# Attention scores rewritten from split float32r query/key parts to plain fp32 operands, with evacuation work and score PSUM layout redistributed

A Trainium2 kernel in raw Bass, reviewed for correctness before it was run.

## The reference

~~~python
import numpy as np
import jax
import jax.numpy as jnp
def _softmax(x, axis=-1):
    return jax.nn.softmax(x, axis=axis)
def _gelu(x):
    return jax.nn.gelu(x, approximate=True)
def _silu(x):
    return jax.nn.silu(x)
def _sigmoid(x):
    return jax.nn.sigmoid(x)
def _layernorm(x, axis=-1, eps=1e-05):
    m = jnp.mean(x, axis=axis, keepdims=True)
    v = jnp.var(x, axis=axis, keepdims=True)
    return (x - m) / jnp.sqrt(v + eps)
def _scatter_add(tgt, idx, src, axis=0):
    return tgt.at[idx].add(src)
def _segment_sum(src, seg, n):
    return jax.ops.segment_sum(src, seg, n)
kernel_name = 'mk_flamingo_gated_d1_seqx_r4_2e12b6'
def setup_inputs(seed: int=0):
    np.random.seed(seed)
    _w = jnp.asarray
    def _rec_inputs():
        import jax
        import jax.numpy as jnp
        _rk = jax.random.key(seed)
        x = -0.0002928 + 1 * jax.random.normal(jax.random.fold_in(_rk, 1), (2, 512, 256), jnp.float32)
        _lenS = 512 - jax.random.randint(jax.random.fold_in(_rk, 7), (2,), 0, max(1, 512 // 4) + 1, jnp.int32)
        _lenS2 = 1024 - jax.random.randint(jax.random.fold_in(_rk, 8), (2,), 0, max(1, 1024 // 4) + 1, jnp.int32)
        _ctx_1024P = jax.random.normal(jax.random.fold_in(_rk, 11), (2, 16, 256), jnp.float32)
        _ctx_1024c = jax.random.dirichlet(jax.random.fold_in(_rk, 511), 0.3 * jnp.ones((16,), jnp.float32), (2, 1024))
        _ctx_1024t = jnp.einsum('bsk,bkd->bsd', _ctx_1024c, _ctx_1024P)
        _ctx_1024t = _ctx_1024t * jax.lax.rsqrt(jnp.mean(jnp.square(_ctx_1024t)) + 1e-12) * 0.953939
        ctx_1024 = -1.39393e-06 + 0.999914 * (_ctx_1024t + 0.3 * jax.random.normal(jax.random.fold_in(_rk, 611), (2, 1024, 256), jnp.float32))
        _validS = jnp.arange(512)[None, :] < _lenS[:, None]
        _validS2 = jnp.arange(1024)[None, :] < _lenS2[:, None]
        _causal = jnp.tril(jnp.ones((512, 512), dtype=bool))
        mask_BxSxS2_bk1 = jnp.broadcast_to(_validS2[:, None, :], (2, 512, 1024))
        _g = jax.random.normal(jax.random.fold_in(_rk, 9001), (2, 1), jnp.float32)
        _g = jnp.sign(_g) * jnp.maximum(jnp.abs(_g), 1.0) + (_g == 0) * 1.0
        g_xattn = _g[0]
        g_ffn = _g[1]
        return (x, ctx_1024, mask_BxSxS2_bk1, g_xattn, g_ffn)
    x, ctx_1024, mask_BxSxS2_bk1, g_xattn, g_ffn = _rec_inputs()
    def _L0_xattn_setup():
        import jax, jax.numpy as jnp
        import numpy as np
        DIM = 256
        HEADS = 16
        DIM_HEAD = 64
        INNER = HEADS * DIM_HEAD
        B, N = (2, 512)
        key = jax.random.key(seed)
        ks = jax.random.split(key, 8)
        q = jax.random.normal(ks[0], (B, N, DIM), dtype=jnp.float32)
        k = jax.random.normal(ks[1], (B, N, DIM), dtype=jnp.float32)
        v = jax.random.normal(ks[2], (B, N, DIM), dtype=jnp.float32)
        causal = jnp.triu(jnp.ones((N, N), dtype=jnp.bool_), k=1)
        mask = jnp.broadcast_to(causal, (B, N, N))
        s = 0.02
        Wq = jax.random.normal(ks[3], (DIM, INNER), dtype=jnp.float32) * s
        Wk = jax.random.normal(ks[4], (DIM, INNER), dtype=jnp.float32) * s
        Wv = jax.random.normal(ks[5], (DIM, INNER), dtype=jnp.float32) * s
        Wo = jax.random.normal(ks[6], (INNER, DIM), dtype=jnp.float32) * s
        bo = jnp.zeros((DIM,), dtype=jnp.float32)
        return {'q': q, 'k': k, 'v': v, 'mask': mask, 'Wq': Wq, 'Wk': Wk, 'Wv': Wv, 'Wo': Wo, 'bo': bo}
    _L0_xattn_all = _L0_xattn_setup()
    _L0_xattn_in = {k: v for k, v in _L0_xattn_all.items() if k in ('Wq', 'Wk', 'Wv', 'Wo', 'bo')}
    del _L0_xattn_all
    def _L0_ffn_setup():
        import jax, jax.numpy as jnp
        import numpy as np
        H = 256
        I = 256
        E = 8
        key = jax.random.key(seed)
        ks = jax.random.split(key, 8)
        s = 0.02
        x = jax.random.normal(ks[0], (4, 512, H), dtype=jnp.float32)
        Wg = jax.random.normal(ks[1], (H, E), dtype=jnp.float32) * s
        bg = jnp.zeros((E,), dtype=jnp.float32)
        W1 = jax.random.normal(ks[2], (E, H, I), dtype=jnp.float32) * s
        b1 = jnp.zeros((E, I), dtype=jnp.float32)
        W2 = jax.random.normal(ks[3], (E, I, H), dtype=jnp.float32) * s
        b2 = jnp.zeros((E, H), dtype=jnp.float32)
        return {'x': x, 'Wg': Wg, 'bg': bg, 'W1': W1, 'b1': b1, 'W2': W2, 'b2': b2}
    _L0_ffn_all = _L0_ffn_setup()
    _L0_ffn_in = {k: v for k, v in _L0_ffn_all.items() if k in ('Wg', 'bg', 'W1', 'b1', 'W2', 'b2')}
    del _L0_ffn_all
    return {'x': x, 'ctx_1024': ctx_1024, 'mask_BxSxS2_bk1': mask_BxSxS2_bk1, 'g_xattn': g_xattn, 'g_ffn': g_ffn, 'L0_xattn_Wq': _L0_xattn_in['Wq'], 'L0_xattn_Wk': _L0_xattn_in['Wk'], 'L0_xattn_Wv': _L0_xattn_in['Wv'], 'L0_xattn_Wo': _L0_xattn_in['Wo'], 'L0_xattn_bo': _L0_xattn_in['bo'], 'L0_ffn_Wg': _L0_ffn_in['Wg'], 'L0_ffn_bg': _L0_ffn_in['bg'], 'L0_ffn_W1': _L0_ffn_in['W1'], 'L0_ffn_b1': _L0_ffn_in['b1'], 'L0_ffn_W2': _L0_ffn_in['W2'], 'L0_ffn_b2': _L0_ffn_in['b2']}
def reference(x, ctx_1024, mask_BxSxS2_bk1, g_xattn, g_ffn, L0_xattn_Wq, L0_xattn_Wk, L0_xattn_Wv, L0_xattn_Wo, L0_xattn_bo, L0_ffn_Wg, L0_ffn_bg, L0_ffn_W1, L0_ffn_b1, L0_ffn_W2, L0_ffn_b2):
    import jax
    import jax.numpy as jnp
    def _L0_xattn_ref(q, k, v, mask, Wq, Wk, Wv, Wo, bo):
        import jax, jax.numpy as jnp
        import numpy as np
        DIM = 256
        HEADS = 16
        DIM_HEAD = 64
        INNER = HEADS * DIM_HEAD
        B, N = (2, 512)
        h, d = (HEADS, DIM_HEAD)
        scale = d ** (-0.5)
        b, n, _ = q.shape
        def heads_split(x):
            return x.reshape(b, -1, h, d).transpose(0, 2, 1, 3)
        qh = heads_split(q @ Wq)
        kh = heads_split(k @ Wk)
        vh = heads_split(v @ Wv)
        dots = jnp.einsum('bhid,bhjd->bhij', qh, kh) * scale
        mask_value = -jnp.finfo(dots.dtype).max
        dots = jnp.where(mask[:, None, :, :], mask_value, dots)
        attn = jax.nn.softmax(dots, axis=-1)
        out = jnp.einsum('bhij,bhjd->bhid', attn, vh)
        out = out.transpose(0, 2, 1, 3).reshape(b, n, h * d)
        out = out @ Wo + bo
        return out
    def _L0_ffn_ref(x, Wg, bg, W1, b1, W2, b2):
        import jax, jax.numpy as jnp
        import numpy as np
        H = 256
        I = 256
        E = 8
        B, S, Hd = x.shape
        xf = x.reshape(-1, Hd)
        logits = xf @ Wg + bg
        gates = jax.nn.softmax(logits, axis=-1)
        idx = jnp.argmax(gates, axis=-1)
        h = jax.nn.gelu(jnp.einsum('th,ehi->tei', xf, W1) + b1, approximate=False)
        y = jnp.einsum('tei,eih->teh', h, W2) + b2
        out = jnp.take_along_axis(y, idx[:, None, None], axis=1)[:, 0, :]
        return out.reshape(B, S, Hd)
    x = x + jnp.tanh(g_xattn[0]) * _L0_xattn_ref(_layernorm(x, axis=-1), ctx_1024, ctx_1024, mask_BxSxS2_bk1, L0_xattn_Wq, L0_xattn_Wk, L0_xattn_Wv, L0_xattn_Wo, L0_xattn_bo)
    x = x + jnp.tanh(g_ffn[0]) * _L0_ffn_ref(_layernorm(x, axis=-1), L0_ffn_Wg, L0_ffn_bg, L0_ffn_W1, L0_ffn_b1, L0_ffn_W2, L0_ffn_b2)
    return x
_drawn_inputs = setup_inputs
def setup_inputs(seed=0):
    import zlib
    import numpy as np
    out = dict(_drawn_inputs(seed))
    spreads = {'L0_xattn_bo': (0.0, 0.1),
     'L0_ffn_bg': (0.0, 0.1),
     'L0_ffn_b1': (0.0, 0.476),
     'L0_ffn_b2': (0.0, 0.1)}
    factors = {'L0_xattn_Wq': 7.689, 'L0_xattn_Wk': 7.007}
    for name, (base, spread) in spreads.items():
        noise = np.random.default_rng([zlib.crc32(name.encode()), seed]).standard_normal(out[name].shape)
        drawn = base * np.exp(spread * noise) if base else spread * noise
        out[name] = jnp.asarray(drawn.astype(out[name].dtype))
    for name, factor in factors.items():
        out[name] = (out[name] * factor).astype(out[name].dtype)
    return out
~~~

## The kernel before

This version passed the check below.

Parts that the change does not touch are left out, as marked.

~~~python
from contextlib import ExitStack
import math
import concourse.bass as bass
from concourse import mybir
ALU = mybir.AluOpType
ACT = mybir.ActivationFunctionType
AX = mybir.AxisListType
F32 = mybir.dt.float32
BF16 = mybir.dt.bfloat16
I32 = mybir.dt.int32
U8 = mybir.dt.uint8
U16 = mybir.dt.uint16
F32R = mybir.dt.float32r
P = 128
EPS = 1e-5
def flamingo_kernel(nc, x, ctx_in, mask, g_xattn, g_ffn, wq, wk, wv, wo, bo, wg, bg, w1, b1, w2, b2, out):
    B, N, D = x.shape
    S = ctx_in.shape[1]
    INNER = wq.shape[1]
    DH = 64
    H = INNER // DH
    E, _, I = w1.shape
    SCALE = DH ** -0.5
    BIG = 3.3e38
    DC = D // P
    IC = I // P
    QT = N // P
    TT = B * QT
    T = B * N
    CK = 256
    KT = CK // P
    NC = S // CK
    M = INNER // P
    PER = 2 * M
    UNITS = 1 + M // 2 + KT * INNER // 512
    UNITS_ACT = 1 + M // 2 + 2
    UNITS_DVE = M // 2 + 2
    NT = TT + E
    RW = D + 4
    MEAN, VAR, RSTD, TOKEN = D, D + 1, D + 2, D + 3
    NOWHERE = T
    sorted_rows = nc.dram_tensor("sorted_rows", [NT * P, RW], F32, kind="Internal").ap()
    with ExitStack() as stack:
        def sb(name, shape, dt=F32):
            return stack.enter_context(nc.sbuf_tensor(name, shape, dt))
        def sem(name):
            return stack.enter_context(nc.semaphore(name))
# ... lines 48 to 60 left out
        ident = sb("ident", [P, P])
        ident_bf = sb("ident_bf", [P, P], BF16)
        ones = sb("ones", [P, P])
        before = sb("before", [P, P])
# ... lines 65 to 67 left out
        empty_row = sb("empty_row", [P, RW])
        stats = sb("stats", [P, TT, 6])
        std = sb("std", [P, TT])
        eps = sb("eps", [P, 1])
        warm = sb("warm", [P, 1])
        xnT = sb("xnT", [P, DC, T])
        q_parts = sb("q_parts", [P, M, 2, N], F32R)
        rowmin = sb("rowmin", [P, TT, NC])
        fullrow = sb("fullrow", [P, TT])
        chunkmin = sb("chunkmin", [P, B, NC])
        fullb = sb("fullb", [P, B])
        visit_p = sb("visit_p", [P, B, NC])
        visited = sb("visited", [1, NC])
        visit_cmp = sb("visit_cmp", [1, NC + 1, NC])
        visit_cum = sb("visit_cum", [1, NC])
        visit_no = sb("visit_no", [1, NC + 1])
        visit = sb("visit", [1, B * (NC + 2)], I32)
        ctx_sb = sb("ctx_sb", [P, KT, D])
        k_hi = sb("k_hi", [P, M, 2, CK], F32R)
        k_lo = sb("k_lo", [P, M, 2, CK], F32R)
        v_sb = sb("v_sb", [P, KT, INNER])
        maskneg = sb("maskneg", [P, QT, CK], BF16)
        probs = sb("probs", [P, 2, 2, 2, CK])
        pT = sb("pT", [P, 2, 2, KT, CK])
        ctxT = pT[:, 0, 0]
        xn = pT[:].rearrange("p a h k n -> p (a h k n)").rearrange("p (t d) -> p t d", d=D)
        cmax = sb("cmax", [P, 2, 2, 2])
        negm = sb("negm", [P, QT, H])
        lsum = sb("lsum", [P, QT, H])
        r_col = sb("r_col", [P, 2, 2, 2])
        rinv = sb("rinv", [P, 2, 2, 2, DH])
        rinv_b = sb("rinv_b", [P, 2, CK])
        negm_run = sb("negm_run", [P, QT, H])
        l_run = sb("l_run", [P, QT, H])
# ... lines 102 to 114 left out
        routed = [0]
        def over_probs(shape, dt=F32):
            size = math.prod(shape[1:])
            part = routing[0:shape[0], routed[0]:routed[0] + size]
# ... lines 119 to 150 left out
        s_bank = [stack.enter_context(nc.psum_tensor(f"s_bank{i}", [P, 2, 512], F32)) for i in range(2)]
        one_bank = [stack.enter_context(nc.psum_tensor(f"bank{i}", [P, 512], F32)) for i in range(4)]
# ... lines 153 to 197 left out
        attn_done = sem("attn_done")
        state_copied = sem("state_copied")
        s_wo = sem("s_wo")
        s_w1 = sem("s_w1")
        s_w2 = sem("s_w2")
        q_ps = sem("q_ps")
        q_hi_ready = sem("q_hi_ready")
        q_lo_ready = sem("q_lo_ready")
        zeroed = sem("zeroed")
        wo_ready = sem("wo_ready")
        x2_ready = sem("x2_ready")
        xn2_ready = sem("xn2_ready")
        xt2_ps = sem("xt2_ps")
        xt2_sb = sem("xt2_sb")
        logit_ps = sem("logit_ps")
# ... lines 213 to 232 left out
        y_taken = sem("y_taken")
        b2_added = sem("b2_added")
        s_out = sem("s_out")
        def chunk_dst(u):
            if u == 0:
                return ctxT.rearrange("p c k -> p (c k)")
            v = u - 1 - M // 2
            half = INNER // 512
            return v_sb[:, v // half, (v % half) * 512:(v % half + 1) * 512]
        head_rows = [slice(r * DH, (r + 1) * DH) for r in range(2)]
        def k_parts(k, u, rows_of):
            for r in range(2):
                yield (k[head_rows[rows_of[r]], 2 * u - 2:2 * u, r, :],
                       bank[u % 4][head_rows[r], :].rearrange("p (m k) -> p m k", k=CK))
        block = stack.enter_context(nc.Block())
        @block.sync
        def _(sp):
            def load_x(b):
                sp.dma_start(x_sb[:, b * QT:(b + 1) * QT, :],
                             x[b].rearrange("(q p) d -> p q d", p=P)).then_inc(s_x[b], 16)
# ... lines 253 to 267 left out
            for b in range(B):
# ... lines 269 to 272 left out
                with sp.Fori(0, NC) as i:
                    with sp.If(sp.snap(left) > 0):
                        c = sp.snap(chunk, min_val=0, max_val=NC - 1)
                        n = sp.snap(done)
                        sp.wait_ge(proj_ps, n * UNITS + 1)
                        sp.dma_start(ctx_sb[:], ctx_in[b, bass.ds(c * CK, CK), :]
                                     .rearrange("(t p) d -> p t d", p=P)).then_inc(s_ctx, 16)
# ... lines 280 to 285 left out
                if b == 0:
                    sp.dma_start(wo_sb[:], wo.rearrange("(m p) d -> p m d", p=P)).then_inc(s_wo, 16)
                    sp.wait_ge(empty_ready, 2)
                    sp.dma_start(sorted_rows.rearrange("(t p) r -> p t r", p=P),
                                 empty_row[:].unsqueeze(1).broadcast_to([P, NT, RW])).then_inc(s_empty, 16)
            sp.wait_ge(x2_ready, QT)
            sp.dma_start(b2_sb, b2.unsqueeze(0).broadcast_to([P, E, D])).then_inc(s_b2, 16)
            n = sp.snap(done)
            sp.wait_ge(proj_ps, n * UNITS + 1)
            sp.dma_start(w1_sb, w1.rearrange("e (c p) i -> p e c i", p=P)).then_inc(s_w1, 16)
            sp.wait_ge(attn_done, B)
            sp.dma_start(b1_sb, b1.unsqueeze(0).broadcast_to([P, E, I])).then_inc(s_b1, 16)
            sp.dma_start(w2_sb, w2.rearrange("e (c p) d -> p e c d", p=P)).then_inc(s_w2, 16)
            sp.wait_ge(s_sorted, 16 * TT)
# ... lines 300 to 308 left out
        def _(pool):
            nc.gpsimd.memset(ident[:], 0.0).then_inc(pool_step, 1)
            nc.gpsimd.memset(ident_bf[:], 0.0).then_inc(pool_step, 1)
            nc.gpsimd.memset(eps[:], EPS).then_inc(ident_ready, 1)
            nc.gpsimd.memset(ones[:], 1.0).then_inc(ident_ready, 1)
            for e in range(E):
                nc.gpsimd.memset(first_w[:, e:e + 1], float(E - e)).then_inc(ident_ready, 1)
            pool.wait_ge(pool_step, 2)
            for m in (ident, ident_bf):
                nc.gpsimd.affine_select(out=m[:], in_=m[:], compare_op=ALU.not_equal, fill=1.0, base=0,
                                        pattern=[[-1, P]], channel_multiplier=1).then_inc(ident_ready, 1)
            nc.gpsimd.iota(rows[:, :, TOKEN:RW].rearrange("p t o -> p (t o)").bitcast(I32), pattern=[[P, TT]], base=0,
                           channel_multiplier=1)
            nc.gpsimd.iota(tile_start[:], pattern=[[P, TT]], base=0, channel_multiplier=0,
                           allow_small_or_imprecise_dtypes=True)
            nc.gpsimd.iota(tile_no[:], pattern=[[1, NT + 2]], base=0, channel_multiplier=0,
                           allow_small_or_imprecise_dtypes=True)
            nc.gpsimd.iota(e_before[:], pattern=[[-1, E], [1, E]], base=0, channel_multiplier=0,
                           allow_small_or_imprecise_dtypes=True)
            nc.gpsimd.memset(before[:], 1.0).then_inc(pool_step, 1)
            pool.wait_ge(pool_step, 3)
            nc.gpsimd.tensor_scalar(e_before[:], e_before[:], 0.0, None, ALU.is_lt)
            nc.gpsimd.affine_select(out=before[:], in_=before[:], compare_op=ALU.is_gt, fill=0.0, base=0,
                                    pattern=[[1, P]], channel_multiplier=-1).then_inc(route_const, 1)
            nc.gpsimd.memset(k_lo[:].bitcast(F32), 0.0).then_inc(zeroed, 1)
            nc.gpsimd.memset(empty_row[:, 0:TOKEN], 0.0).then_inc(empty_ready, 1)
            nc.gpsimd.memset(empty_row[:, TOKEN:RW].bitcast(I32), NOWHERE).then_inc(empty_ready, 1)
            pool.wait_ge(gate_ready, 1)
            pool.wait_ge(ln_ready, TT)
            nc.gpsimd.tensor_scalar(bo_sb[:], bo_sb[:], gate[:, 0:1], None, ALU.mult).then_inc(pool_step, 1)
            pool.wait_ge(pool_step, 4)
            nc.gpsimd.tensor_tensor(x_sb, x_sb, bo_sb[:].unsqueeze(1).broadcast_to([P, TT, D]),
                                    ALU.add).then_inc(xb_ready, 1)
            pool.wait_ge(s_b2, 16)
            nc.gpsimd.tensor_scalar(b2_sb, b2_sb, gate[:, 1:2], None, ALU.mult).then_inc(b2_ready, 1)
            pool.wait_ge(s_empty, 16)
            pool.wait_ge(place_ready, 1)
# ... lines 346 to 354 left out
            for i in range(NT // 2):
                with pool.If(used > i):
                    for s in range(2 * i, 2 * i + 2):
                        pool.wait_ge(y_taken, s + 3)
                        nc.gpsimd.indirect_dma_start(out=out_rows, in_=srow[:, s, 0:D], in_offset=None,
                                                     out_offset=bass.IndirectOffsetOnAxis(
                                                         ap=srow[:, s, TOKEN:RW].bitcast(I32), axis=0),
                                                     bounds_check=T - 1, oob_is_err=False).then_inc(s_out, 16)
                    pool.reg_add(written, written, 32)
                with pool.Else():
# ... lines 365 to 367 left out
        def _(act):
            act.dma_start(gate_in[:, 0:1], g_xattn.unsqueeze(0).broadcast_to([P, 1])).then_inc(s_small, 16)
            act.dma_start(gate_in[:, 1:2], g_ffn.unsqueeze(0).broadcast_to([P, 1])).then_inc(s_small, 16)
            act.dma_start(bo_sb[:], bo.unsqueeze(0).broadcast_to([P, D])).then_inc(s_small, 16)
            act.dma_start(bg_sb[:], bg.unsqueeze(0).broadcast_to([P, E])).then_inc(s_small, 16)
            act.dma_start(wg_sb[:], wg.rearrange("(c p) e -> p c e", p=P)).then_inc(s_small, 16)
            act.wait_ge(ident_ready, E + 4)
# ... lines 375 to 384 left out
            def take_xt2(tt):
                act.wait_ge(xt2_ps, tt + 1)
                nc.scalar.copy(xnT[:, :, tt * P:(tt + 1) * P],
                               bank[2 + tt % 2][:, 0:D].rearrange("p (c n) -> p c n", c=DC)).then_inc(xt2_sb, 1)
            std1(0)
            act.wait_ge(pro_ps, 1)
            nc.scalar.copy(xnT[:, 0, 0:N], bank[4]).then_inc(pro_act, 1)
            done = act.alloc_register("act_done")
            act.reg_mov(done, 0)
            left = act.alloc_register("act_left")
            merges = act.alloc_register("act_merges")
            act.reg_mov(merges, 0)
            later = act.alloc_register("act_later")
            for b in range(B):
                for m in range(M):
                    act.wait_ge(q_ps, b * M + m + 1)
                    for h in range(2):
                        nc.scalar.copy(q_parts[head_rows[h], m, h, :], bank[m % 4][head_rows[h], :])\
                            .then_inc(q_hi_ready, 1)
                    if b == 0 and m == 1:
                        std1(1)
                        act.wait_ge(s_small, 16 * 5)
                        nc.scalar.activation(gate[:], gate_in[:], ACT.Tanh).then_inc(gate_ready, 1)
                act.reg_mov(later, 0)
                if b == 0:
                    act.wait_ge(pro_ps, 3)
                    nc.scalar.copy(xnT[:, 0, N:T], bank[4]).then_inc(pro_act, 1)
                    act.wait_ge(pro_ps, 4)
                    nc.scalar.copy(xnT[:, 1, N:T], bank[5]).then_inc(pro_act, 1)
                else:
                    for q in range(QT):
                        std2(q)
                act.wait_ge(visit_ready, b + 1)
                act.reg_mov(left, act.value_load(visit[0:1, b * (NC + 2):b * (NC + 2) + 1], min_val=1, max_val=NC))
                with act.Fori(0, NC) as i:
                    with act.If(act.snap(left) > 0):
                        n = act.snap(done)
                        units = n * UNITS
                        g = n * PER
                        act.wait_ge(proj_ps, units + 2)
                        nc.scalar.copy(chunk_dst(0), bank[0]).then_inc(proj_act, 1)
                        for u in range(1, 1 + M // 2):
                            act.wait_ge(proj_ps, units + (u + 2))
                            for rows_of in ((0, 1), (1, 0)):
                                for dst, src in k_parts(k_hi, u, rows_of):
                                    last = nc.scalar.copy(dst, src)
                            last.then_inc(proj_act, 1)
                        def take_v(u):
                            act.wait_ge(proj_ps, units + (u + 2))
                            nc.scalar.copy(chunk_dst(u), bank[u - 1]).then_inc(proj_act, 1)
                        take_v(1 + M // 2)
                        def take_pT(u):
                            act.wait_ge(ptrans_ready, g * 2 + (2 * u + 1))
                            act.wait_ge(o_ready, g + (max(u - 1, 0) + 1))
                            nc.scalar.copy(pT[:, u % 2, 0].rearrange("p t n -> p (t n)"), bank[4]).then_inc(pT_act, 1)
                        def take_rinv(u):
                            act.wait_ge(rinv_ps, g + (u + 1))
                            act.wait_ge(o_taken, g + (max(u - 1, 0) + 1))
                            nc.scalar.copy(rinv_b[:, u % 2, :], bank[7][:, 0:CK]).then_inc(rinv_taken, 1)
                        for u in range(PER):
                            m, j = u // 2, u % 2
                            act.wait_ge(negm_ready, g + (u + 1))
                            for i in range(2):
                                if i == 1 and u >= 1:
                                    take_pT(u - 1)
                                if i == 0 and u >= 2:
                                    act.wait_ge(ptrans_ready, g * 2 + 2 * (u - 1))
                                for h in range(2):
                                    col = negm[:, 2 * j + i, 2 * m + h:2 * m + h + 1]
                                    last = nc.scalar.activation(probs[:, u % 2, i, h, :],
                                                                s_bank[u % 2][:, i, h * CK:(h + 1) * CK], ACT.Exp,
                                                                bias=col, scale=SCALE,
                                                                accum_out=lsum[:, 2 * j + i, 2 * m + h:2 * m + h + 1])
                            last.then_inc(probs_ready, 1)
                            if u == 0:
                                take_v(3 + M // 2)
                            if u >= 1:
# ... lines 462 to 466 left out
                        with act.If(act.snap(later) > 0):
                            k = act.snap(merges)
                            act.wait_ge(merge_arg, k + 1)
                            nc.scalar.activation(w_old[:], w_old[:], ACT.Exp)
                            nc.scalar.activation(w_new[:], w_new[:], ACT.Exp).then_inc(merge_exp, 1)
                            act.reg_add(merges, merges, 1)
                        with act.Else():
# ... lines 474 to 486 left out
            with act.Fori(0, NT // 2) as i:
                with act.If(act.snap(left) > 0):
# ... lines 489 to 491 left out
                    for s in range(2):
                        act.wait_ge(hT_ps, 2 * i + (s + 1))
                        act.wait_ge(y_ps, 2 * i + (s + 1))
                        nc.scalar.copy(hT[:, s, :], bank[4 + s][:, 0:I]).then_inc(hT_ready, 1)
                    act.reg_add(left, left, -1)
                with act.Else():
                    act.nop()
        @block.vector
        def _(dve):
# ... lines 501 to 507 left out
            def variance(tiles):
# ... lines 509 to 513 left out
                last.then_inc(var_ready, 1)
            def norm(a, z, dst, ready):
                stds[0] += 1
                dve.wait_ge(std_ready, stds[0])
                then(nc.vector.reciprocal(rows[:, a:z, RSTD:RSTD + 1].rearrange("p t o -> p (t o)"), std[:, a:z]))
                for t in range(a, z):
                    nc.vector.tensor_scalar(dst[:, t, :], x_sb[:, t, :], rows[:, t, MEAN:MEAN + 1],
                                            rows[:, t, RSTD:RSTD + 1], ALU.subtract, ALU.mult).then_inc(ready, 1)
            def take_q(b, m):
                dve.wait_ge(q_hi_ready, (b * M + m + 1) * 2)
                for h in range(2):
                    nc.vector.tensor_tensor(q_parts[head_rows[1 - h], m, h, :], bank[m % 4][head_rows[h], :],
                                            q_parts[head_rows[h], m, h, :].bitcast(F32), ALU.subtract)\
                        .then_inc(q_lo_ready, 1)
            def any_visible(b):
                tiles_b = slice(b * QT, (b + 1) * QT)
                dve.wait_ge(s_mask[b], 16)
                for t in range(b * QT, (b + 1) * QT, 2):
                    pairs = mask_sb[:, t:t + 2, :].rearrange("p t k -> p (t k)").bitcast(U16)
                    last = nc.vector.tensor_reduce(rowmin[:, t:t + 2, :].rearrange("p t c -> p (t c)"),
                                                   pairs.rearrange("p (n k) -> p n k", k=CK // 2), AX.X, ALU.min)
                then(last)
                then(nc.vector.tensor_scalar(rowmin[:, tiles_b], rowmin[:, tiles_b], 257.0, None, ALU.is_ge))
# ... lines 537 to 539 left out
                nc.vector.tensor_tensor(visit_p[:, b], fullb[:, b:b + 1].broadcast_to([P, NC]), chunkmin[:, b],
                                        ALU.subtract).then_inc(visit_part, 1)
            def to_visit(b):
                dve.wait_ge(route_const, 1)
                dve.wait_ge(visit_ps, b + 1)
# ... lines 545 to 548 left out
                then(nc.vector.tensor_tensor(visit_cmp[:, :, 0:NC - 1],
                                             visit_cum[:, 0:NC - 1].unsqueeze(1).broadcast_to([1, NC + 1, NC - 1]),
                                             tile_no[:, 0:NC + 1].unsqueeze(2).broadcast_to([1, NC + 1, NC - 1]),
                                             ALU.is_le))
                then(nc.vector.tensor_reduce(visit_no[:], visit_cmp[:, :, 0:NC - 1], AX.X, ALU.add))
# ... lines 554 to 556 left out
            dve.wait_ge(s_x[0], 16)
            variance(range(QT))
            norm(0, QT, xn, ln_ready)
            dve.wait_ge(pro_ps, 2)
            nc.vector.tensor_copy(xnT[:, 1, 0:N], bank[5]).then_inc(pro_dve, 1)
            any_visible(0)
            take_q(0, 0)
            take_q(0, 1)
            dve.wait_ge(s_x[1], 16)
            variance(range(QT, TT))
            to_visit(0)
            take_q(0, 2)
            take_q(0, 3)
            norm(QT, TT, xn, ln_ready)
            for m in range(4, M):
                take_q(0, m)
            done = dve.alloc_register("dve_done")
            dve.reg_mov(done, 0)
            left = dve.alloc_register("dve_left")
            chunk = dve.alloc_register("dve_chunk")
            merges = dve.alloc_register("dve_merges")
# ... lines 578 to 607 left out
                    dve.wait_ge(x2_ready, tt + 1)
                    variance([tt])
                    norm(tt, tt + 1, xn2, xn2_ready)
                    if tt == QT + 1:
                        route(0)
            for b in range(B):
                if b == 0:
                    dve.wait_ge(zeroed, 1)
                else:
                    for m in range(M):
                        take_q(b, m)
                        if m == 1:
                            any_visible(b)
                    to_visit(b)
                    dve.wait_ge(xb_ready, 1)
                    after_attention(b - 1)
# ... lines 624 to 628 left out
                with dve.Fori(0, NC) as i:
                    with dve.If(dve.snap(left) > 0):
                        c = dve.snap(chunk, min_val=0, max_val=NC - 1)
                        n = dve.snap(done)
                        slot = dve.snap(dve.snap(later, min_val=0, max_val=1) * (B - b) + b, min_val=0, max_val=B)
                        units = n * UNITS
                        g = n * PER
                        dve.wait_ge(scores_ready, g + 1)
                        nc.vector.tensor_scalar(maskneg[:], mask_sb[:, b * QT:(b + 1) * QT, bass.ds(c * CK, CK)],
                                                -BIG, None, ALU.mult).then_inc(mask_ready, 1)
                        dve.reg_mov(chunk, dve.value_load(visit[0:1, bass.ds(i + (b * (NC + 2) + 2), 1)], min_val=0,
                                                        max_val=NC - 1))
                        for u in range(1, 1 + M // 2):
                            dve.wait_ge(proj_act, n * UNITS_ACT + (u + 1))
                            for (dst, src), (hi, _) in zip(k_parts(k_lo, u, (0, 1)), k_parts(k_hi, u, (0, 1))):
                                last = nc.vector.tensor_tensor(dst, src, hi.bitcast(F32), ALU.subtract)
                            last.then_inc(proj_dve, 1)
                        def take_v(u):
                            dve.wait_ge(proj_ps, units + (u + 2))
                            nc.vector.tensor_copy(chunk_dst(u), bank[u - 1]).then_inc(proj_dve, 1)
                        def take_max(u):
                            m, j = u // 2, u % 2
                            dve.wait_ge(scores_ready, g + (u + 2))
                            nc.vector.tensor_reduce(cmax[:, u % 2], s_bank[u % 2][:].rearrange("p i (h k) -> p i h k", h=2),
                                                    AX.X, ALU.max).then_inc(cmax_done, 1)
                            dve.wait_ge(cmax_done, g + (u + 1))
                            nc.vector.tensor_scalar(negm[:, 2 * j:2 * j + 2, 2 * m:2 * m + 2], cmax[:, u % 2], -SCALE,
                                                    None, ALU.mult).then_inc(negm_ready, 1)
                        def take_sum(u):
                            m, j = u // 2, u % 2
# ... lines 659 to 661 left out
                            dve.wait_ge(r_col_ready, g + (u + 1))
                            nc.vector.tensor_copy(rinv[:, u % 2], r_col[:, u % 2].unsqueeze(3)
                                                  .broadcast_to([P, 2, 2, DH]))\
                                .then_inc(rinv_ready, 1)
                        def take_pT(u):
# ... lines 667 to 690 left out
                        with dve.If(dve.snap(later) > 0):
# ... lines 692 to 695 left out
                            nc.vector.tensor_tensor(w_old[:], negm_new[:], negm_run[:], ALU.subtract)
                            nc.vector.tensor_tensor(w_new[:], negm_new[:], negm[:], ALU.subtract).then_inc(merge_arg, 1)
                            dve.wait_ge(merge_exp, k + 1)
                            nc.vector.tensor_copy(negm_run[:], negm_new[:])
# ... lines 700 to 734 left out
                    with dve.Else():
                        dve.nop()
                nc.vector.memset(cmax[:], 0.0).then_inc(attn_done, 1)
            after_attention(B - 1)
            route(1)
# ... lines 740 to 766 left out
            def norm_pair(i):
                dve.wait_ge(s_rows, i * 16 + 16)
                for s in range(2):
                    row = srow[:, bass.ds(2 * i + s, 1), :].rearrange("p t r -> p (t r)")
                    nc.vector.tensor_scalar(sxn[:, s, :], row[:, 0:D], row[:, MEAN:MEAN + 1], row[:, RSTD:RSTD + 1],
                                            ALU.subtract, ALU.mult).then_inc(sxn_ready, 1)
            def take_sxT(i):
                for s in range(2):
# ... lines 775 to 816 left out
        def _(pe):
# ... lines 818 to 857 left out
            def xn2_transposes(tt):
# ... lines 859 to 861 left out
                for c in range(DC):
                    last = nc.tensor.transpose(bank[2 + tt % 2][:, c * P:(c + 1) * P], xn2[:, tt, c * P:(c + 1) * P],
                                               ident[:])
                last.then_inc(xt2_ps, 1)
            def tile_logits(tt):
                pe.wait_ge(xt2_sb, tt + 1)
                for c in range(DC):
                    last = nc.tensor.matmul(bank[4 + tt // QT][:, (tt % QT) * E:(tt % QT + 1) * E], xnT[:, c, tt * P:(tt + 1) * P],
                                            wg_sb[:, c, :], start=(c == 0), stop=(c == DC - 1))
                return last
            for b in range(B):
                for m in range(M):
                    if m >= 4:
                        pe.wait_ge(q_lo_ready, (b * M + m - 3) * 2)
                    for c in range(DC):
                        if b == 0 and m == 0 and c == 1:
                            pe.wait_ge(pro_dve, 1)
                        last = nc.tensor.matmul(bank[m % 4], wq_sb[:, c, m * P:(m + 1) * P],
                                                xnT[:, c, b * N:(b + 1) * N], start=(c == 0), stop=(c == DC - 1))
                    last.then_inc(q_ps, 1)
                    if m == 2 + 4 * b:
                        visit_sum(b)
                if b == 0:
                    xn_transposes(1)
                    pe.wait_ge(s_wkv, 32)
                else:
                    output_projection(b - 1)
                pe.wait_ge(visit_ready, b + 1)
                pe.wait_ge(q_lo_ready, (b * M + M - 3) * 2)
                pe.reg_mov(later, 0)
                pe.reg_mov(left, pe.value_load(visit[0:1, b * (NC + 2):b * (NC + 2) + 1], min_val=1, max_val=NC))
                with pe.Fori(0, NC) as i:
                    with pe.If(pe.snap(left) > 0):
                        n = pe.snap(done)
                        g = n * PER
                        ua, ud = n * UNITS_ACT, n * UNITS_DVE
                        pe.wait_ge(s_ctx, n * 16 + 16)
                        for c in range(DC):
                            for t in range(KT):
                                last = nc.tensor.transpose(bank[0][:, c * CK + t * P:c * CK + (t + 1) * P],
                                                           ctx_sb[:, t, c * P:(c + 1) * P], ident[:])
                        last.then_inc(proj_ps, 1)
                        pe.wait_ge(proj_act, ua + 1)
                        pe.wait_ge(q_lo_ready, (b + 1) * M * 2)
                        pe.wait_ge(pro_act, 3)
                        for u in range(1, 1 + M // 2):
                            for i in range(2):
                                m = 2 * (u - 1) + i
                                for c in range(DC):
                                    last = nc.tensor.matmul(bank[u % 4][:, i * CK:(i + 1) * CK],
                                                            wk_sb[:, c, m * P:(m + 1) * P], ctxT[:, c, :],
                                                            start=(c == 0), stop=(c == DC - 1))
                            last.then_inc(proj_ps, 1)
                        def project_v(units):
                            pe.wait_ge(o_taken, g + 1)
                            for u in units:
                                v = u - 1 - M // 2
                                t, half = v // (INNER // 512), v % (INNER // 512)
                                for c in range(DC):
                                    last = nc.tensor.matmul(bank[4 + v], ctxT[:, c, t * P:(t + 1) * P],
                                                            wv_sb[:, c, half * 512:(half + 1) * 512],
                                                            start=(c == 0), stop=(c == DC - 1))
                                last.then_inc(proj_ps, 1)
                        def scores(u):
                            if u >= 2:
                                pe.wait_ge(probs_ready, g + (u - 1))
                            m, j = u // 2, u % 2
                            for i in range(2):
                                q = 2 * j + i
                                s = s_bank[u % 2][:, i, :]
                                nc.tensor.matmul(s.rearrange("p (h k) -> p h k", h=2), ident_bf[:],
                                                 maskneg[:, q, :].unsqueeze(1).broadcast_to([P, 2, CK]),
                                                 start=True, stop=False)
                                for h in range(2):
                                    for k in (k_lo, k_hi):
                                        last = nc.tensor.matmul(s[:, h * CK:(h + 1) * CK],
                                                                q_parts[:, m, h, q * P:(q + 1) * P], k[:, m, h, :],
                                                                start=False, stop=(h == 1 and k is k_hi))
                            last.then_inc(scores_ready, 1)
                        def transposes(u):
                            pe.wait_ge(probs_ready, g + (u + 1))
                            if u >= 1:
                                pe.wait_ge(pT_act, g + u)
                                pe.wait_ge(pT_dve, g + u)
                            for h in range(2):
                                for t in range(KT):
                                    for i in range(2):
                                        last = nc.tensor.transpose(bank[4 + h][:, t * CK + i * P:t * CK + (i + 1) * P],
                                                                   probs[:, u % 2, i, h, t * P:(t + 1) * P], ident[:])
                                last.then_inc(ptrans_ready, 1)
                        def values(u):
# ... lines 953 to 965 left out
                            for t in range(KT):
                                for h in range(2):
                                    last = nc.tensor.matmul(bank[6][h * DH:(h + 1) * DH, 0:CK],
                                                            v_sb[:, t, (2 * m + h) * DH:(2 * m + h + 1) * DH],
                                                            pT[:, u % 2, h, t, :], start=(t == 0), stop=(t == KT - 1))
                            last.then_inc(o_ready, 1)
                        project_v(range(1 + M // 2, 3 + M // 2))
                        pe.wait_ge(proj_dve, ud + M // 2)
                        pe.wait_ge(mask_ready, n + 1)
                        scores(0)
                        project_v(range(3 + M // 2, UNITS))
                        scores(1)
                        pe.wait_ge(proj_act, ua + UNITS_ACT)
                        pe.wait_ge(proj_dve, ud + UNITS_DVE)
                        for u in range(PER):
                            if 2 <= u + 1 < PER:
# ... lines 982 to 1025 left out
            nc.tensor.matmul(bank[4][:, 0:E], before[:], count, start=True, stop=True)
            nc.tensor.matmul(bank[4][:, E:2 * E], ones[:], count, start=True, stop=True).then_inc(rank_ps, 1)
            pe.wait_ge(s_w1, 16)
            pe.wait_ge(s_w2, 16)
# ... lines 1030 to 1078 left out
_INS = ['x', 'ctx_1024', 'mask_BxSxS2_bk1', 'g_xattn', 'g_ffn', 'L0_xattn_Wq', 'L0_xattn_Wk', 'L0_xattn_Wv',
        'L0_xattn_Wo', 'L0_xattn_bo', 'L0_ffn_Wg', 'L0_ffn_bg', 'L0_ffn_W1', 'L0_ffn_b1', 'L0_ffn_W2', 'L0_ffn_b2']
def kernel(**inputs):
# ... lines 1082 to 1087 left out
    for name in _INS:
        a = _np.ascontiguousarray(inputs[name])
        arrays[f"in_{name}_dram"] = a
        args.append(nc.dram_tensor(f"in_{name}_dram", a.shape, _mybir.dt.from_np(a.dtype), kind="ExternalInput").ap())
    shape = inputs['x'].shape
    args.append(nc.dram_tensor("out_0_dram", shape, _mybir.dt.float32, kind="ExternalOutput").ap())
# ... lines 1094 to 1097 left out
~~~

## The change

The change drops the hi/lo float32r decomposition of queries and keys. Each is kept once in fp32 (`q_sb`, `k_sb`), and each head is contracted over its own 64 partitions. ScalarE evacuates the even q projections and odd k units, and VectorE the others, so no bank is copied twice. Each head gets its own PSUM bank in `s_bank`, so the two 64-row tiles never write the same bank. The zero-padding memset and its semaphore are removed, and `to_visit(0)` moves earlier.

~~~diff
--- before.py
+++ after.py
@@ -9,9 +9,8 @@
 BF16 = mybir.dt.bfloat16
 I32 = mybir.dt.int32
 U8 = mybir.dt.uint8
 U16 = mybir.dt.uint16
-F32R = mybir.dt.float32r
 P = 128
 EPS = 1e-5
 def flamingo_kernel(nc, x, ctx_in, mask, g_xattn, g_ffn, wq, wk, wv, wo, bo, wg, bg, w1, b1, w2, b2, out):
     B, N, D = x.shape
@@ -32,10 +31,10 @@
     NC = S // CK
     M = INNER // P
     PER = 2 * M
     UNITS = 1 + M // 2 + KT * INNER // 512
-    UNITS_ACT = 1 + M // 2 + 2
-    UNITS_DVE = M // 2 + 2
+    UNITS_ACT = 1 + M // 4 + 2
+    UNITS_DVE = M // 4 + 2
     NT = TT + E
     RW = D + 4
     MEAN, VAR, RSTD, TOKEN = D, D + 1, D + 2, D + 3
     NOWHERE = T
@@ -70,9 +69,9 @@
         std = sb("std", [P, TT])
         eps = sb("eps", [P, 1])
         warm = sb("warm", [P, 1])
         xnT = sb("xnT", [P, DC, T])
-        q_parts = sb("q_parts", [P, M, 2, N], F32R)
+        q_sb = sb("q_sb", [P, M, N])
         rowmin = sb("rowmin", [P, TT, NC])
         fullrow = sb("fullrow", [P, TT])
         chunkmin = sb("chunkmin", [P, B, NC])
         fullb = sb("fullb", [P, B])
@@ -82,10 +81,9 @@
         visit_cum = sb("visit_cum", [1, NC])
         visit_no = sb("visit_no", [1, NC + 1])
         visit = sb("visit", [1, B * (NC + 2)], I32)
         ctx_sb = sb("ctx_sb", [P, KT, D])
-        k_hi = sb("k_hi", [P, M, 2, CK], F32R)
-        k_lo = sb("k_lo", [P, M, 2, CK], F32R)
+        k_sb = sb("k_sb", [P, M, CK])
         v_sb = sb("v_sb", [P, KT, INNER])
         maskneg = sb("maskneg", [P, QT, CK], BF16)
         probs = sb("probs", [P, 2, 2, 2, CK])
         pT = sb("pT", [P, 2, 2, KT, CK])
@@ -200,11 +198,10 @@
         s_wo = sem("s_wo")
         s_w1 = sem("s_w1")
         s_w2 = sem("s_w2")
         q_ps = sem("q_ps")
-        q_hi_ready = sem("q_hi_ready")
-        q_lo_ready = sem("q_lo_ready")
-        zeroed = sem("zeroed")
+        q_act = sem("q_act")
+        q_dve = sem("q_dve")
         wo_ready = sem("wo_ready")
         x2_ready = sem("x2_ready")
         xn2_ready = sem("xn2_ready")
         xt2_ps = sem("xt2_ps")
@@ -235,16 +232,14 @@
         s_out = sem("s_out")
         def chunk_dst(u):
             if u == 0:
                 return ctxT.rearrange("p c k -> p (c k)")
+            if u <= M // 2:
+                return k_sb[:, 2 * u - 2:2 * u, :].rearrange("p m k -> p (m k)")
             v = u - 1 - M // 2
             half = INNER // 512
             return v_sb[:, v // half, (v % half) * 512:(v % half + 1) * 512]
         head_rows = [slice(r * DH, (r + 1) * DH) for r in range(2)]
-        def k_parts(k, u, rows_of):
-            for r in range(2):
-                yield (k[head_rows[rows_of[r]], 2 * u - 2:2 * u, r, :],
-                       bank[u % 4][head_rows[r], :].rearrange("p (m k) -> p m k", k=CK))
         block = stack.enter_context(nc.Block())
         @block.sync
         def _(sp):
             def load_x(b):
@@ -329,9 +324,8 @@
             pool.wait_ge(pool_step, 3)
             nc.gpsimd.tensor_scalar(e_before[:], e_before[:], 0.0, None, ALU.is_lt)
             nc.gpsimd.affine_select(out=before[:], in_=before[:], compare_op=ALU.is_gt, fill=0.0, base=0,
                                     pattern=[[1, P]], channel_multiplier=-1).then_inc(route_const, 1)
-            nc.gpsimd.memset(k_lo[:].bitcast(F32), 0.0).then_inc(zeroed, 1)
             nc.gpsimd.memset(empty_row[:, 0:TOKEN], 0.0).then_inc(empty_ready, 1)
             nc.gpsimd.memset(empty_row[:, TOKEN:RW].bitcast(I32), NOWHERE).then_inc(empty_ready, 1)
             pool.wait_ge(gate_ready, 1)
             pool.wait_ge(ln_ready, TT)
@@ -395,14 +389,12 @@
             merges = act.alloc_register("act_merges")
             act.reg_mov(merges, 0)
             later = act.alloc_register("act_later")
             for b in range(B):
-                for m in range(M):
+                for m in range(0, M, 2):
                     act.wait_ge(q_ps, b * M + m + 1)
-                    for h in range(2):
-                        nc.scalar.copy(q_parts[head_rows[h], m, h, :], bank[m % 4][head_rows[h], :])\
-                            .then_inc(q_hi_ready, 1)
-                    if b == 0 and m == 1:
+                    nc.scalar.copy(q_sb[:, m, :], bank[m % 4]).then_inc(q_act, 1)
+                    if b == 0 and m == 0:
                         std1(1)
                         act.wait_ge(s_small, 16 * 5)
                         nc.scalar.activation(gate[:], gate_in[:], ACT.Tanh).then_inc(gate_ready, 1)
                 act.reg_mov(later, 0)
@@ -422,14 +414,11 @@
                         units = n * UNITS
                         g = n * PER
                         act.wait_ge(proj_ps, units + 2)
                         nc.scalar.copy(chunk_dst(0), bank[0]).then_inc(proj_act, 1)
-                        for u in range(1, 1 + M // 2):
+                        for u in range(1, 1 + M // 2, 2):
                             act.wait_ge(proj_ps, units + (u + 2))
-                            for rows_of in ((0, 1), (1, 0)):
-                                for dst, src in k_parts(k_hi, u, rows_of):
-                                    last = nc.scalar.copy(dst, src)
-                            last.then_inc(proj_act, 1)
+                            nc.scalar.copy(chunk_dst(u), bank[u % 4]).then_inc(proj_act, 1)
                         def take_v(u):
                             act.wait_ge(proj_ps, units + (u + 2))
                             nc.scalar.copy(chunk_dst(u), bank[u - 1]).then_inc(proj_act, 1)
                         take_v(1 + M // 2)
@@ -451,9 +440,9 @@
                                     act.wait_ge(ptrans_ready, g * 2 + 2 * (u - 1))
                                 for h in range(2):
                                     col = negm[:, 2 * j + i, 2 * m + h:2 * m + h + 1]
                                     last = nc.scalar.activation(probs[:, u % 2, i, h, :],
-                                                                s_bank[u % 2][:, i, h * CK:(h + 1) * CK], ACT.Exp,
+                                                                s_bank[u % 2][:, h, i * CK:(i + 1) * CK], ACT.Exp,
                                                                 bias=col, scale=SCALE,
                                                                 accum_out=lsum[:, 2 * j + i, 2 * m + h:2 * m + h + 1])
                             last.then_inc(probs_ready, 1)
                             if u == 0:
@@ -519,13 +508,10 @@
                 for t in range(a, z):
                     nc.vector.tensor_scalar(dst[:, t, :], x_sb[:, t, :], rows[:, t, MEAN:MEAN + 1],
                                             rows[:, t, RSTD:RSTD + 1], ALU.subtract, ALU.mult).then_inc(ready, 1)
             def take_q(b, m):
-                dve.wait_ge(q_hi_ready, (b * M + m + 1) * 2)
-                for h in range(2):
-                    nc.vector.tensor_tensor(q_parts[head_rows[1 - h], m, h, :], bank[m % 4][head_rows[h], :],
-                                            q_parts[head_rows[h], m, h, :].bitcast(F32), ALU.subtract)\
-                        .then_inc(q_lo_ready, 1)
+                dve.wait_ge(q_ps, b * M + m + 1)
+                nc.vector.tensor_copy(q_sb[:, m, :], bank[m % 4]).then_inc(q_dve, 1)
             def any_visible(b):
                 tiles_b = slice(b * QT, (b + 1) * QT)
                 dve.wait_ge(s_mask[b], 16)
                 for t in range(b * QT, (b + 1) * QT, 2):
@@ -559,17 +545,15 @@
             norm(0, QT, xn, ln_ready)
             dve.wait_ge(pro_ps, 2)
             nc.vector.tensor_copy(xnT[:, 1, 0:N], bank[5]).then_inc(pro_dve, 1)
             any_visible(0)
-            take_q(0, 0)
             take_q(0, 1)
+            to_visit(0)
             dve.wait_ge(s_x[1], 16)
             variance(range(QT, TT))
-            to_visit(0)
-            take_q(0, 2)
             take_q(0, 3)
             norm(QT, TT, xn, ln_ready)
-            for m in range(4, M):
+            for m in range(5, M, 2):
                 take_q(0, m)
             done = dve.alloc_register("dve_done")
             dve.reg_mov(done, 0)
             left = dve.alloc_register("dve_left")
@@ -610,12 +594,10 @@
                     norm(tt, tt + 1, xn2, xn2_ready)
                     if tt == QT + 1:
                         route(0)
             for b in range(B):
-                if b == 0:
-                    dve.wait_ge(zeroed, 1)
-                else:
-                    for m in range(M):
+                if b > 0:
+                    for m in range(1, M, 2):
                         take_q(b, m)
                         if m == 1:
                             any_visible(b)
                     to_visit(b)
@@ -637,20 +619,18 @@
                         nc.vector.tensor_scalar(maskneg[:], mask_sb[:, b * QT:(b + 1) * QT, bass.ds(c * CK, CK)],
                                                 -BIG, None, ALU.mult).then_inc(mask_ready, 1)
                         dve.reg_mov(chunk, dve.value_load(visit[0:1, bass.ds(i + (b * (NC + 2) + 2), 1)], min_val=0,
                                                         max_val=NC - 1))
-                        for u in range(1, 1 + M // 2):
-                            dve.wait_ge(proj_act, n * UNITS_ACT + (u + 1))
-                            for (dst, src), (hi, _) in zip(k_parts(k_lo, u, (0, 1)), k_parts(k_hi, u, (0, 1))):
-                                last = nc.vector.tensor_tensor(dst, src, hi.bitcast(F32), ALU.subtract)
-                            last.then_inc(proj_dve, 1)
+                        for u in range(2, 1 + M // 2, 2):
+                            dve.wait_ge(proj_ps, units + (u + 2))
+                            nc.vector.tensor_copy(chunk_dst(u), bank[u % 4]).then_inc(proj_dve, 1)
                         def take_v(u):
                             dve.wait_ge(proj_ps, units + (u + 2))
                             nc.vector.tensor_copy(chunk_dst(u), bank[u - 1]).then_inc(proj_dve, 1)
                         def take_max(u):
                             m, j = u // 2, u % 2
                             dve.wait_ge(scores_ready, g + (u + 2))
-                            nc.vector.tensor_reduce(cmax[:, u % 2], s_bank[u % 2][:].rearrange("p i (h k) -> p i h k", h=2),
+                            nc.vector.tensor_reduce(cmax[:, u % 2], s_bank[u % 2][:].rearrange("p h (i k) -> p i h k", i=2),
                                                     AX.X, ALU.max).then_inc(cmax_done, 1)
                             dve.wait_ge(cmax_done, g + (u + 1))
                             nc.vector.tensor_scalar(negm[:, 2 * j:2 * j + 2, 2 * m:2 * m + 2], cmax[:, u % 2], -SCALE,
                                                     None, ALU.mult).then_inc(negm_ready, 1)
@@ -871,9 +851,9 @@
                 return last
             for b in range(B):
                 for m in range(M):
                     if m >= 4:
-                        pe.wait_ge(q_lo_ready, (b * M + m - 3) * 2)
+                        pe.wait_ge(q_dve if m % 2 else q_act, b * M // 2 + m // 2 - 1)
                     for c in range(DC):
                         if b == 0 and m == 0 and c == 1:
                             pe.wait_ge(pro_dve, 1)
                         last = nc.tensor.matmul(bank[m % 4], wq_sb[:, c, m * P:(m + 1) * P],
@@ -886,9 +866,9 @@
                     pe.wait_ge(s_wkv, 32)
                 else:
                     output_projection(b - 1)
                 pe.wait_ge(visit_ready, b + 1)
-                pe.wait_ge(q_lo_ready, (b * M + M - 3) * 2)
+                pe.wait_ge(q_act, b * M // 2 + M // 2 - 1)
                 pe.reg_mov(later, 0)
                 pe.reg_mov(left, pe.value_load(visit[0:1, b * (NC + 2):b * (NC + 2) + 1], min_val=1, max_val=NC))
                 with pe.Fori(0, NC) as i:
                     with pe.If(pe.snap(left) > 0):
@@ -901,9 +881,10 @@
                                 last = nc.tensor.transpose(bank[0][:, c * CK + t * P:c * CK + (t + 1) * P],
                                                            ctx_sb[:, t, c * P:(c + 1) * P], ident[:])
                         last.then_inc(proj_ps, 1)
                         pe.wait_ge(proj_act, ua + 1)
-                        pe.wait_ge(q_lo_ready, (b + 1) * M * 2)
+                        pe.wait_ge(q_act, (b + 1) * M // 2)
+                        pe.wait_ge(q_dve, (b + 1) * M // 2)
                         pe.wait_ge(pro_act, 3)
                         for u in range(1, 1 + M // 2):
                             for i in range(2):
                                 m = 2 * (u - 1) + i
@@ -925,19 +906,18 @@
                         def scores(u):
                             if u >= 2:
                                 pe.wait_ge(probs_ready, g + (u - 1))
                             m, j = u // 2, u % 2
+                            for h in range(2):
+                                nc.tensor.matmul(s_bank[u % 2][:, h, :], ident_bf[:],
+                                                 maskneg[:, 2 * j:2 * j + 2, :].rearrange("p q k -> p (q k)"),
+                                                 start=True, stop=False)
                             for i in range(2):
                                 q = 2 * j + i
-                                s = s_bank[u % 2][:, i, :]
-                                nc.tensor.matmul(s.rearrange("p (h k) -> p h k", h=2), ident_bf[:],
-                                                 maskneg[:, q, :].unsqueeze(1).broadcast_to([P, 2, CK]),
-                                                 start=True, stop=False)
                                 for h in range(2):
-                                    for k in (k_lo, k_hi):
-                                        last = nc.tensor.matmul(s[:, h * CK:(h + 1) * CK],
-                                                                q_parts[:, m, h, q * P:(q + 1) * P], k[:, m, h, :],
-                                                                start=False, stop=(h == 1 and k is k_hi))
+                                    last = nc.tensor.matmul(s_bank[u % 2][:, h, i * CK:(i + 1) * CK],
+                                                            q_sb[head_rows[h], m, q * P:(q + 1) * P],
+                                                            k_sb[head_rows[h], m, :], start=False, stop=(i == 1))
                             last.then_inc(scores_ready, 1)
                         def transposes(u):
                             pe.wait_ge(probs_ready, g + (u + 1))
                             if u >= 1:
@@ -969,9 +949,10 @@
                                                             v_sb[:, t, (2 * m + h) * DH:(2 * m + h + 1) * DH],
                                                             pT[:, u % 2, h, t, :], start=(t == 0), stop=(t == KT - 1))
                             last.then_inc(o_ready, 1)
                         project_v(range(1 + M // 2, 3 + M // 2))
-                        pe.wait_ge(proj_dve, ud + M // 2)
+                        pe.wait_ge(proj_act, ua + 1 + M // 4)
+                        pe.wait_ge(proj_dve, ud + M // 4)
                         pe.wait_ge(mask_ready, n + 1)
                         scores(0)
                         project_v(range(3 + M // 2, UNITS))
                         scores(1)
~~~

## The check

The check is the build for the chip, then a run in the instruction-level simulator with its race detector on. The run must end, and the outputs must be finite and agree with the reference within bounds. The ways it can end:

A. it passes
B. a data race: two accesses to the same memory (SBUF, PSUM or DRAM) that nothing orders, a PSUM bank conflict among them
C. a semaphore race: a wait that different increments can meet, or an increment or clear that is not ordered with a wait and can change what the wait sees
D. deadlock or hang: instructions wait on each other for ever, whether the build finds the cycle, the simulator stops, or the run times out
E. NaN or inf turns up in an output or on the way
F. wrong values: finite, but they differ from the reference by more than the check allows
G. a read of memory that was never written or still holds another tile's data, or an access out of bounds
H. the build refuses the kernel: no space, an operand or instruction that the hardware rules do not allow, or a check of the builder such as low-precision accumulation
I. the chip stops the program with an error

## The review, before the run

Sizes: M=8, PER=16, KT=2, CK=256, QT=4, UNITS=9. UNITS_ACT becomes 5 and UNITS_DVE becomes 4.

**Projection counts.** ScalarE increments `proj_act` for ctxT, k units 1 and 3, and two v units, which makes 5. VectorE increments `proj_dve` for k units 2 and 4 and two v units, which makes 4. PE waits on `ua + 1 + M // 4` (ua+3: ctxT, u=1, u=3) and `ud + M // 4` (ud+2: u=2, u=4) before `scores(0)`. All four k units are then out of banks 1, 2, 3, 0, and `k_sb` is complete. VectorE's new wait `units + (u + 2)` uses the same offset as ScalarE's existing waits.

**q counts.** Each batch gives 4 `q_act` (m=0,2,4,6) and 4 `q_dve` (m=1,3,5,7). PE at m=4..7 waits for `b * M // 2 + m // 2 - 1`, which is 1,1,2,2 for b=0 and 5,5,6,6 for b=1. Each value is exactly the evacuation of m-4, the previous user of that bank. Before the ctx transposes write bank 0, `q_act >= b*4 + 3` covers m=4. Before the k units write banks 1 to 3, both semaphores must reach `(b + 1) * M // 2`, which also orders every write of `q_sb` before `scores`.

**Reuse.** `q_sb` for b=1 is written only after `q_ps` from PE, which follows batch 0's scores in PE order. `k_sb` of the next chunk is written after `proj_ps`, also behind the earlier scores.

**Deadlock.** VectorE in `to_visit(0)` needs `visit_sum(0)`, issued after PE's m=2. PE reaches that without any q evacuation, and `any_visible(0)` comes earlier on VectorE. ScalarE's `std1(1)` now follows m=0 and waits on VectorE's second `variance`, which needs only `to_visit(0)` and `s_x[1]`. PE m=6 waits for ScalarE's m=2, behind that variance. No cycle forms. In b=1, `range(1, M, 2)` still includes m=1, so `any_visible(1)` runs before `visit_sum(1)` at m=6.

**Removed `zeroed`.** It guarded only the `k_lo` memset. The earlier Pool constants are covered by `route_const`.

**Score layout.** The mask matmul fills bank h with columns (i,k) from `maskneg[:, 2 * j:2 * j + 2, :]`, which is 512 columns with start=True. The QK products then add onto column halves i with start=False. `take_max` reads `p h (i k) -> p i h k`, so `cmax` stays (i,h). The Exp reads `[:, h, i * CK:(i + 1) * CK]` into `probs[:, u % 2, i, h]`. Writer and both readers agree.

**Row tiles.** Head 0 uses rows 0–63 and only bank h=0; head 1 uses rows 64–127 and only bank h=1. The Trainium skill's PSUM page says different row tiles writing one bank × quadrant at once collide, and this layout avoids that. Start partitions 0 and 64 are legal row positions. The second start=True clears only its own bank. As before, stop falls on only one half of the bank.

**Numerics.** Plain fp32 products replace a three-term float32r split, so precision should not fall. The -3.3e38 mask is unchanged and finite. `q_sb` and `k_sb` are written on all 128 partitions before use, and SBUF use shrinks.

**Least trust.** The old VectorE `take_q` waited for ScalarE, so anything after it on VectorE also implied ScalarE's bank reads. That link is gone. `xn2_transposes` writes bank 2, whose m=6 of b=1 is read by ScalarE. A chain runs from the ScalarE copy to `std2`, `std_ready`, `norm`, `xn2_ready` and then PE, which holds; PE's wait for `q_act` at `(b + 1) * M // 2` in the chunk covers that read already. `output_projection(0)` is not shown. If it used bank 0 and relied only on a VectorE signal, ScalarE's m=4 read would be unordered. Banks 4, 6 and 7 are idle then, so they are the likelier choice. A leftover `F32R` in an omitted line would stop the build, but every operand shown is consistent.

A 86%, B 6%, C 1%, D 2%, E 0.5%, F 2%, G 0.5%, H 1.5%, I 0.5%.

Forecast: A

## The result

The version passed the check. It also gave the right result on a Trainium2 chip.

## Why

The check ended without a race, and the chip agreed. The places below are where the rewrite could most easily have gone wrong.

**Bank reuse during the q projection.** PE writes q unit m into `bank[m % 4]`, so m=4 reuses the bank of m=0.
- ScalarE now takes even m and VectorE odd m. They use different banks: 0 and 2 against 1 and 3.
- PE waits on `q_dve if m % 2 else q_act`, at `b * M // 2 + m // 2 - 1`. For m=4..7 that is 1, 1, 2, 2 in batch 0 and 5, 5, 6, 6 in batch 1.
- Each value is exactly the copy of m-4. One less would let PE overwrite a bank still being read. Swapping the two semaphores would wait on the other engine, which holds a different bank.

**From q to the chunk.** The ctx transposes write `bank[0]`, whose last q unit is m=4. `pe.wait_ge(q_act, b * M // 2 + M // 2 - 1)` gives 3 or 7, and the third `q_act` of a batch is m=4. Two further waits at `(b + 1) * M // 2` then cover all of `q_sb` and the other banks.

**From k to the scores.** k units 1 to 4 go to banks 1, 2, 3, 0. Bank indices 0 to 7 are used, while `s_bank` holds four banks and `one_bank` four, which is all of PSUM. Some `bank` entries must therefore be the score banks; the line that maps them is left out. This makes the waits before `scores(0)` serve twice, for `k_sb` and for the banks.
- `ua + 1 + M // 4` is ua+3: ctxT, unit 1, unit 3.
- `ud + M // 4` is ud+2: units 2 and 4.
- Keeping only the VectorE wait, as before, would leave units 1 and 3 unordered. Before the change VectorE waited for ScalarE on every unit, so one wait was enough.

**Totals.** ScalarE gives 1 + 2 + 2 = 5 per chunk and VectorE 2 + 2 = 4, matching the new `UNITS_ACT` and `UNITS_DVE`. A stale constant would already fail in the first visited chunk: `pe.wait_ge(proj_act, ua + UNITS_ACT)` would ask for 7 where ScalarE gives 5, or the `proj_dve` wait for 6 where VectorE gives 4, and PE would wait for ever (not run).

**Score layout.** The mask matmul, the QK matmuls, `take_max` and the Exp all use bank h, column half i. `cmax` is still filled as (i, h) through `"p h (i k) -> p i h k"`. Leaving the Exp on the old indexing would read head i of tile h in place of head h of tile i, which gives wrong values wherever the two differ; leaving `take_max` on it would hand the Exp a maximum from the other head and tile (neither was run).

**Row tiles.** Each head now contracts 64 rows, from partition 0 or 64. The Trainium skill's PSUM page says two row tiles writing one bank and quadrant at once collide. With bank h for head h they never share one. Keeping the old `s_bank[u % 2][:, i, ...]` layout would have put both in bank i (not run).

**Accumulation.** The mask matmul covers all 512 columns with `start=True`. Both halves then add with `start=False`, so neither overwrites the mask.

**Progress in batch 0.** VectorE's `to_visit(0)` needs PE's `visit_sum(0)`, issued after m=2, and PE waits for no q copy before m=4. ScalarE copies m=0, then sits in `std1(1)` until VectorE's second `variance`. Had `visit_sum(0)` come after m=6, PE at m=6 would wait for ScalarE's m=2 copy, which follows `std1(1)` and so `variance` and `to_visit(0)`: a cycle (not run).

**Not settled.** The bodies of `output_projection`, `visit_sum`, `std1` and `std2` and VectorE's two `take_v` calls are not printed, so what is said of them rests on the passing run. The size of the numerical margin is not shown either.

## On a chip

Nothing shown says whether the simulator's check for PSUM bank conflicts covers two row tiles writing one bank and quadrant together; the skill's PSUM page measures this on trn2 as error 1004 at four or more columns, or silently wrong sums at one or two columns. In the code each head has its own bank, and the chip gave the right result. How many chip runs were made is not shown.

## The review in hindsight

The forecast was right. What decided it was counting both halves of the split evacuation: "PE waits on `ua + 1 + M // 4` (ua+3: ctxT, u=1, u=3) and `ud + M // 4` (ud+2: u=2, u=4)", together with 1,1,2,2 and 5,5,6,6 for the q banks. Checking the writer and both readers of the new score layout closed the wrong-value path.

The best step was asking which orderings the old ScalarE-to-VectorE chain had given for free. "That link is gone" led to bank 2 and to the chain through `std2` and `xn2_ready`.

One gap is real. The review says the k units are out of "banks 1, 2, 3, 0" but not why the scores need those banks empty. Eight `bank` indices beside four banks in `s_bank` and four in `one_bank` imply shared memory, so that wait guards PSUM as well as `k_sb`. The doubt about `output_projection(0)` concerned a body that is left out; the run closed it.

## What to carry to other kernels

When work that one engine did after another is split between the two, list what the old chain ordered for free, and check that each consumer is now ordered after every engine whose copy it depends on, which may take both semaphores. Recount increments per trip, and recheck every constant that multiplies a trip number. When a contraction is cut to 64 rows, give tiles in different row groups different PSUM banks, and change the mask, the accumulating matmuls and every reader to the new layout together.
